# Raw-Bass three-layer max-aggregation GraphSAGE kernel: edge gathers, running-max scan with cross-partition joins, histogram of segment ends, and projections

A Trainium2 kernel in raw Bass, reviewed for correctness before it was run.

## The reference

~~~python
import numpy as np
import jax
import jax.numpy as jnp
def _softmax(x, axis=-1):
    return jax.nn.softmax(x, axis=axis)
def _gelu(x):
    return jax.nn.gelu(x, approximate=True)
def _silu(x):
    return jax.nn.silu(x)
def _sigmoid(x):
    return jax.nn.sigmoid(x)
def _layernorm(x, axis=-1, eps=1e-05):
    m = jnp.mean(x, axis=axis, keepdims=True)
    v = jnp.var(x, axis=axis, keepdims=True)
    return (x - m) / jnp.sqrt(v + eps)
def _scatter_add(tgt, idx, src, axis=0):
    return tgt.at[idx].add(src)
def _segment_sum(src, seg, n):
    return jax.ops.segment_sum(src, seg, n)
kernel_name = 'mk_gnn_preln_d1_gnn_r16_14283c'
def setup_inputs(seed: int=0):
    np.random.seed(seed)
    _w = jnp.asarray
    def _rec_inputs():
        import jax
        import jax.numpy as jnp
        _gk = jax.random.key(seed)
        x = -0.000202 + 1 * jax.random.normal(jax.random.fold_in(_gk, 1), (6250, 128), jnp.float32)
        src = jax.random.randint(jax.random.fold_in(_gk, 2), (200000,), 0, 6250, jnp.int32)
        dst = jnp.minimum((6250 * jax.random.uniform(jax.random.fold_in(_gk, 3), (200000,)) ** 2.0).astype(jnp.int32), 99999)
        _o = jnp.argsort(dst, stable=True)
        src = src[_o]
        dst = dst[_o]
        return (x, src, dst)
    x, src, dst = _rec_inputs()
    def _L0_gnn_setup():
        import jax, jax.numpy as jnp
        import numpy as np
        N = 3125
        E = 50000
        DIN = 128
        H = 256
        DOUT = 128
        NEG_SLOPE = 0.01
        def _lin(key, din, dout):
            return jax.random.normal(key, (din, dout), jnp.float32) * (1.0 / np.sqrt(din))
        def _sage_conv(x, src, dst, Wl, bl, Wr):
            agg = jax.ops.segment_max(x[src], dst, num_segments=x.shape[0])
            agg = jnp.where(jnp.isfinite(agg), agg, 0.0)
            return agg @ Wl + bl + x @ Wr
        key = jax.random.key(seed)
        ks = jax.random.split(key, 10)
        return {'x': jax.random.normal(ks[0], (N, DIN), jnp.float32), 'edge_index': jax.random.randint(ks[1], (2, E), 0, N, dtype=jnp.int64), 'Wl1': _lin(ks[2], DIN, H), 'bl1': jnp.zeros((H,), jnp.float32), 'Wr1': _lin(ks[3], DIN, H), 'Wl2': _lin(ks[4], H, H), 'bl2': jnp.zeros((H,), jnp.float32), 'Wr2': _lin(ks[5], H, H), 'Wl3': _lin(ks[6], H, DOUT), 'bl3': jnp.zeros((DOUT,), jnp.float32), 'Wr3': _lin(ks[7], H, DOUT)}
    _L0_gnn_all = _L0_gnn_setup()
    _L0_gnn_in = {k: v for k, v in _L0_gnn_all.items() if k in ('Wl1', 'bl1', 'Wr1', 'Wl2', 'bl2', 'Wr2', 'Wl3', 'bl3', 'Wr3')}
    del _L0_gnn_all
    return {'x': x, 'src': src, 'dst': dst, 'L0_gnn_Wl1': _L0_gnn_in['Wl1'], 'L0_gnn_bl1': _L0_gnn_in['bl1'], 'L0_gnn_Wr1': _L0_gnn_in['Wr1'], 'L0_gnn_Wl2': _L0_gnn_in['Wl2'], 'L0_gnn_bl2': _L0_gnn_in['bl2'], 'L0_gnn_Wr2': _L0_gnn_in['Wr2'], 'L0_gnn_Wl3': _L0_gnn_in['Wl3'], 'L0_gnn_bl3': _L0_gnn_in['bl3'], 'L0_gnn_Wr3': _L0_gnn_in['Wr3']}
def reference(x, src, dst, L0_gnn_Wl1, L0_gnn_bl1, L0_gnn_Wr1, L0_gnn_Wl2, L0_gnn_bl2, L0_gnn_Wr2, L0_gnn_Wl3, L0_gnn_bl3, L0_gnn_Wr3):
    import jax
    import jax.numpy as jnp
    def _L0_gnn_ref(x, edge_index, Wl1, bl1, Wr1, Wl2, bl2, Wr2, Wl3, bl3, Wr3):
        import jax, jax.numpy as jnp
        import numpy as np
        N = 3125
        E = 50000
        DIN = 128
        H = 256
        DOUT = 128
        NEG_SLOPE = 0.01
        def _lin(key, din, dout):
            return jax.random.normal(key, (din, dout), jnp.float32) * (1.0 / np.sqrt(din))
        def _sage_conv(x, src, dst, Wl, bl, Wr):
            agg = jax.ops.segment_max(x[src], dst, num_segments=x.shape[0])
            agg = jnp.where(jnp.isfinite(agg), agg, 0.0)
            return agg @ Wl + bl + x @ Wr
        src, dst = (edge_index[0], edge_index[1])
        h = jax.nn.leaky_relu(_sage_conv(x, src, dst, Wl1, bl1, Wr1), NEG_SLOPE)
        h = jax.nn.leaky_relu(_sage_conv(h, src, dst, Wl2, bl2, Wr2), NEG_SLOPE)
        h = jax.nn.leaky_relu(_sage_conv(h, src, dst, Wl3, bl3, Wr3), NEG_SLOPE)
        return h
    edge_index = jnp.stack([src, dst])
    h = jnp.maximum(_layernorm(x, axis=-1), 0.0)
    x = x + _L0_gnn_ref(h, edge_index, L0_gnn_Wl1, L0_gnn_bl1, L0_gnn_Wr1, L0_gnn_Wl2, L0_gnn_bl2, L0_gnn_Wr2, L0_gnn_Wl3, L0_gnn_bl3, L0_gnn_Wr3)
    return x
_drawn_inputs = setup_inputs
def setup_inputs(seed=0):
    import zlib
    import numpy as np
    out = dict(_drawn_inputs(seed))
    spreads = {'L0_gnn_bl1': (0.0, 0.27), 'L0_gnn_bl2': (0.0, 0.1), 'L0_gnn_bl3': (0.0, 0.285)}
    factors = {}
    for name, (base, spread) in spreads.items():
        noise = np.random.default_rng([zlib.crc32(name.encode()), seed]).standard_normal(out[name].shape)
        drawn = base * np.exp(spread * noise) if base else spread * noise
        out[name] = jnp.asarray(drawn.astype(out[name].dtype))
    for name, factor in factors.items():
        out[name] = (out[name] * factor).astype(out[name].dtype)
    return out
~~~

## The kernel

A first version; none has passed the check yet.

The kernel computes the pre-layernorm and three SAGE layers on one core with hand-written semaphores. Sorted edges are split into 128 contiguous runs, gathered into a three-block ring, reduced by a restarting running max and logged to DRAM. A TensorE histogram of `dst` gives the log row at which each node's segment ends. Each layer then joins segments that cross partitions, gathers the end rows, zeroes nodes without edges, and adds the two projections, bias and leaky ReLU, with the residual in the last layer.

~~~python
from contextlib import ExitStack
import concourse.bass as bass
from concourse import mybir
ALU = mybir.AluOpType
ACT = mybir.ActivationFunctionType
AXIS = mybir.AxisListType
F32 = mybir.dt.float32
BF16 = mybir.dt.bfloat16
I32 = mybir.dt.int32
U32 = mybir.dt.uint32
P = 128
LANE_BITS = 7
BLOCKS = 3
BLOCK_COLS = 18
RING_COLS = BLOCKS * BLOCK_COLS
HALF = 5
TAIL_TILES = 2 * HALF
OUT_RING = 5
DMA = 16
LOWEST = -3.4028234663852886e38
SLOPE = 0.01
EPS = 1e-5
NO_NODE = 1 << 20
def gnn_program(nc, x, src, dst, weights, out):
    NODES, F_IN = x.shape
    COLS = src.shape[1]
    TILES = NODES // P
    STEPS = COLS // RING_COLS
    TAIL_STEPS = TILES // TAIL_TILES
    PAIRS = TILES // 2
    assert COLS % RING_COLS == 0 and TILES % TAIL_TILES == 0 and TAIL_TILES % OUT_RING == 0
    assert PAIRS <= STEPS
    shapes = [wl.shape for wl, _, _ in weights]
    F_MAX = max(max(s) for s in shapes)
    KC_MAX = F_MAX // P
    LOG_ROWS = P * COLS + 1
    SCANS_STEP = RING_COLS + 1
    SCANS = STEPS * SCANS_STEP
    STAGED = STEPS * BLOCKS + BLOCKS
    tables = [nc.dram_tensor(f"features_{l}", (NODES, s[0]), F32).ap() for l, s in enumerate(shapes)]
    widths = sorted({s[0] for s in shapes})
    logs = {w: nc.dram_tensor(f"running_max_log_{w}", (LOG_ROWS, w), F32).ap() for w in widths}
    with ExitStack() as ctx:
        def sb(name, shape, dt=F32):
            return ctx.enter_context(nc.sbuf_tensor(name, shape, dt))
        def ps(name, shape, dt=F32):
            return ctx.enter_context(nc.psum_tensor(name, shape, dt))
        def sem(name):
            return ctx.enter_context(nc.semaphore(name))
        ring = sb("ring", [P, RING_COLS * F_MAX])
        second = RING_COLS * F_IN
        x_all = ring[:, 0:TILES * F_IN].rearrange("p (t f) -> p t f", f=F_IN)
        h0_all = ring[:, second:second + TILES * F_IN].rearrange("p (t f) -> p t f", f=F_IN)
        HOT = P + TILES
        HOT_WORDS = RING_COLS * HOT // 2
        assert second >= TILES * F_IN and second + max(TILES * F_IN, HOT_WORDS) <= RING_COLS * F_MAX
        hot = ring[:, second:second + HOT_WORDS].bitcast(BF16).rearrange("p (c h) -> p c h", h=HOT)
        own = sb("own", [P, TILES * F_MAX])
        src_t = sb("src_t", [P, COLS + RING_COLS], I32)
        dst_t = sb("dst_t", [P, COLS], I32)
        restart = sb("restart", [P, COLS])
        dst_lane = sb("dst_lane", [P, COLS], BF16)
        dst_tile = sb("dst_tile", [P, COLS], BF16)
        index_stage = sb("index_stage", [P, BLOCKS, BLOCK_COLS], I32)
        end_row = sb("end_row", [P, TILES + TAIL_TILES], I32)
        end_stage = sb("end_stage", [P, 2, HALF], I32)
        wl_sb, wr_sb, b_sb = [], [], []
        for l, (k, n) in enumerate(shapes):
            wl_sb.append(sb(f"wl{l}", [P, k // P, n]))
            wr_sb.append(sb(f"wr{l}", [P, k // P, n]))
            b_sb.append(sb(f"b{l}", [1, n]))
        lane_i = sb("lane_i", [P, P], I32)
        lane = sb("lane", [P, P])
        lane_bf = sb("lane_bf", [P, P], BF16)
        part_i = sb("part_i", [P, 2], I32)
        part = sb("part", [P, 2])
        ident = sb("ident", [P, P])
        upper = sb("upper", [P, P])
        ones = sb("ones", [P, P])
        prev_last = sb("prev_last", [P, 1], I32)
        cols = sb("cols", [P, 8])
        patch_row = sb("patch_row", [P, 1], I32)
        diag = sb("diag", [P, 2, P])
        join_row = sb("join_row", [P, 2, P])
        stats = sb("stats", [P, TAIL_TILES, 6])
        mean_var = sb("mean_var", [P, TILES, 2])
        std = sb("std", [P, TILES])
        rstd = sb("rstd", [P, TILES])
        shift = sb("shift", [P, TILES])
        eps = sb("eps", [P, 1])
        count = sb("count", [P, TILES])
        total = sb("total", [P, TILES])
        empty_row = sb("empty_row", [1, F_MAX])
        no_hot = sb("no_hot", [P, HOT], BF16)
        upto = sb("upto", [P, TILES])
        ends = sb("ends", [P, TILES])
        zero_tiles = sb("zero_tiles", [P, TILES])
        h_in = [sb(f"h_in{b}", [P, F_MAX]) for b in range(2)]
        h_turned = [sb(f"h_turned{b}", [P, KC_MAX, P]) for b in range(2)]
        agg = [sb(f"agg{b}", [P, KC_MAX * P]) for b in range(2)]
        finite = [sb(f"finite{b}", [P, KC_MAX * P], I32) for b in range(2)]
        z_sum = [sb(f"z_sum{b}", [P, F_MAX]) for b in range(2)]
        h_out = [sb(f"h_out{b}", [P, F_MAX]) for b in range(OUT_RING)]
        carry = sb("carry", [P, F_MAX])
        carry_scan = sb("carry_scan", [P, KC_MAX, P])
        incoming = sb("incoming", [P, KC_MAX, P])
        patch = sb("patch", [P, F_MAX])
        hist_ps = ps("hist_ps", [P, 512])
        turn_ps = [ps(f"turn_ps{b}", [P, 512]) for b in range(2)]
        mm_ps = [ps(f"mm_ps{b}", [P, 512]) for b in range(2)]
        carry_ps = ps("carry_ps", [P, 512])
        back_ps = ps("back_ps", [P, 512])
        x_loaded = [sem(f"x_loaded{s}") for s in range(TAIL_STEPS)]
        edges_loaded, weights_loaded = sem("edges_loaded"), sem("weights_loaded")
        iota_done, const_done, prep_done = sem("iota_done"), sem("const_done"), sem("prep_done")
        stats_done, var_done, std_done, norm_ready = (
            sem("stats_done"), sem("var_done"), sem("std_done"), sem("norm_ready"))
        h0_done, h0_stored, empty_stored = sem("h0_done"), sem("h0_stored"), sem("empty_stored")
        join_diag, join_spread = sem("join_diag"), sem("join_spread")
        index_staged = sem("index_staged")
        landed = [sem(f"landed{b}") for b in range(BLOCKS)]
        scan_done = sem("scan_done")
        logged = [sem(f"logged{b}") for b in range(BLOCKS)]
        hot_ready, hot_used = sem("hot_ready"), [sem(f"hot_used{b}") for b in range(BLOCKS)]
        count_ready, count_spread, ends_step = sem("count_ready"), sem("count_spread"), sem("ends_step")
        in_loaded = [sem(f"in_loaded{b}") for b in range(2)]
        in_turned, in_copied, own_mm, own_done = (
            sem("in_turned"), sem("in_copied"), sem("own_mm"), sem("own_done"))
        carry_turned, join_step, incoming_ready, incoming_turned = (
            sem("carry_turned"), sem("join_step"), sem("incoming_ready"), sem("incoming_turned"))
        patch_landed, patched, patch_stored = sem("patch_landed"), sem("patched"), sem("patch_stored")
        end_staged = sem("end_staged")
        end_landed = [sem(f"end_landed{k}") for k in range(TAIL_TILES)]
        agg_turned, mask_done, agg_done = sem("agg_turned"), sem("mask_done"), sem("agg_done")
        z_ready, sum_done, act_done, h_done = (
            sem("z_ready"), sem("sum_done"), sem("act_done"), sem("h_done"))
        h_stored = [sem(f"h_stored{b}") for b in range(OUT_RING)]
        residual_loaded = sem("residual_loaded")
        LAYERS = len(shapes)
        CONSTS = 15
        PREP = 14
        ENDS = 6
        N_WEIGHTS = 3 * LAYERS * DMA
        PER_OUT = TILES // OUT_RING * DMA
        def log_block(l, step, b):
            w = shapes[l][0]
            body = logs[w][0:P * COLS, :].rearrange("(p c) f -> p (c f)", p=P)
            return body[:, bass.ds((step * BLOCKS + b) * (BLOCK_COLS * w), BLOCK_COLS * w)]
        block = ctx.enter_context(nc.Block())
        @block.gpsimd
        def _(pool):
            pool.iota(lane_i[:, :], [[1, P]], base=0, channel_multiplier=0).then_inc(iota_done, 1)
            pool.iota(part_i[:, 0:1], [[0, 1]], base=0, channel_multiplier=1).then_inc(iota_done, 1)
            pool.iota(part_i[:, 1:2], [[0, 1]], base=0, channel_multiplier=COLS).then_inc(iota_done, 1)
            for l, (w, _n) in enumerate(shapes):
                if l == 0:
                    pool.wait_ge(h0_stored, DMA * TAIL_STEPS)
                else:
                    for b in range(OUT_RING):
                        pool.wait_ge(h_stored[b], PER_OUT * l)
                with pool.Fori(0, STEPS) as i:
                    for b in range(BLOCKS):
                        pool.wait_ge(index_staged, i * BLOCKS + (STAGED * l + b + 1))
                        pool.wait_ge(logged[b], i * DMA + DMA * STEPS * l)
                        for u in range(BLOCK_COLS):
                            c = b * BLOCK_COLS + u
                            pool.wait_ge(iota_done, 3)
                            pool.indirect_dma_start(
                                ring[:, c * w:(c + 1) * w], None, tables[l],
                                bass.IndirectOffsetOnAxis(
                                    ap=index_stage[:, b, u:u + 1].bitcast(U32), axis=0),
                            ).then_inc(landed[b], DMA)
                for b in range(BLOCKS):
                    pool.wait_ge(logged[b], DMA * STEPS * (l + 1))
                pool.wait_ge(prep_done, PREP)
                pool.indirect_dma_start(
                    patch[:, 0:w], None, logs[w],
                    bass.IndirectOffsetOnAxis(ap=patch_row[:, 0:1].bitcast(U32), axis=0),
                ).then_inc(patch_landed, DMA)
                pool.wait_ge(patched, l + 1)
                pool.indirect_dma_start(
                    logs[w], bass.IndirectOffsetOnAxis(ap=patch_row[:, 0:1].bitcast(U32), axis=0),
                    patch[:, 0:w], None,
                ).then_inc(patch_stored, DMA)
                pool.wait_ge(patch_stored, DMA * (l + 1))
                pool.wait_ge(empty_stored, DMA * len(widths))
                with pool.Fori(0, TAIL_STEPS) as i:
                    for k in range(TAIL_TILES):
                        if k % HALF == 0:
                            pool.wait_ge(end_staged, i * 2 + (2 * (TAIL_STEPS + 1) * l + k // HALF + 1))
                        pool.wait_ge(patch_stored, DMA * (l + 1))
                        pool.indirect_dma_start(
                            ring[:, k * w:(k + 1) * w], None, logs[w],
                            bass.IndirectOffsetOnAxis(
                                ap=end_stage[:, k // HALF, k % HALF:k % HALF + 1].bitcast(U32), axis=0),
                        ).then_inc(end_landed[k], DMA)
        @block.vector
        def _(dve):
            dve.memset(ones[:, :], 1.0).then_inc(const_done, 1)
            dve.memset(eps[:, :], EPS).then_inc(const_done, 1)
            dve.memset(zero_tiles[:, :], 0.0).then_inc(const_done, 1)
            dve.memset(src_t[:, COLS:COLS + RING_COLS], 0).then_inc(const_done, 1)
            dve.memset(end_row[:, TILES:TILES + TAIL_TILES], 0).then_inc(const_done, 1)
            dve.memset(incoming[:, :, :], LOWEST).then_inc(const_done, 1)
            dve.memset(carry[:, :], 0.0).then_inc(const_done, 1)
            dve.memset(empty_row[:, :], float("-inf")).then_inc(const_done, 1)
            dve.memset(no_hot[:, :], 0.0).then_inc(const_done, 1)
            dve.memset(prev_last[0:1, :], -1).then_inc(const_done, 1)
            dve.wait_ge(iota_done, 3)
            dve.tensor_copy(lane[:, :], lane_i[:, :]).then_inc(const_done, 1)
            dve.tensor_copy(lane_bf[:, :], lane_i[:, :]).then_inc(const_done, 1)
            dve.tensor_copy(part[:, :], part_i[:, :]).then_inc(const_done, 1)
            dve.wait_ge(const_done, 13)
            dve.tensor_scalar(ident[:, :], lane[:, :], part[:, 0:1], None, ALU.is_equal).then_inc(const_done, 1)
            dve.tensor_scalar(upper[:, :], lane[:, :], part[:, 0:1], None, ALU.is_ge).then_inc(const_done, 1)
            for s in range(TAIL_STEPS):
                dve.wait_ge(x_loaded[s], DMA)
                if s:
                    dve.wait_ge(var_done, TAIL_TILES * s)
                for k in range(TAIL_TILES):
                    dve.bn_stats(stats[:, k, :], x_all[:, s * TAIL_TILES + k, :]).then_inc(stats_done, 1)
                dve.wait_ge(stats_done, TAIL_TILES * (s + 1))
                for k in range(TAIL_TILES):
                    dve.bn_aggr(mean_var[:, s * TAIL_TILES + k, :], stats[:, k, :]).then_inc(var_done, 1)
                t = slice(s * TAIL_TILES, (s + 1) * TAIL_TILES)
                dve.wait_ge(std_done, s + 1)
                dve.reciprocal(rstd[:, t], std[:, t]).then_inc(norm_ready, 1)
                dve.wait_ge(norm_ready, 2 * s + 1)
                dve.scalar_tensor_tensor(out=shift[:, t], in0=mean_var[:, t, 0], scalar=-1.0,
                                         in1=rstd[:, t], op0=ALU.mult, op1=ALU.mult).then_inc(norm_ready, 1)
            dve.wait_ge(edges_loaded, 3 * DMA)
            dve.tensor_scalar(restart[:, :].bitcast(I32), dst_t[:, :], P - 1, None,
                              ALU.bitwise_and).then_inc(prep_done, 1)
            dve.wait_ge(prep_done, 1)
            dve.tensor_copy(dst_lane[:, :], restart[:, :].bitcast(I32)).then_inc(prep_done, 1)
            dve.wait_ge(prep_done, 2)
            dve.tensor_scalar(restart[:, :].bitcast(I32), dst_t[:, :], LANE_BITS, None,
                              ALU.arith_shift_right).then_inc(prep_done, 1)
            dve.wait_ge(prep_done, 3)
            dve.tensor_copy(dst_tile[:, :], restart[:, :].bitcast(I32)).then_inc(prep_done, 1)
            dve.tensor_copy(cols[:, 0:1], dst_t[:, 0:1]).then_inc(prep_done, 1)
            dve.wait_ge(prep_done, 5)
            dve.tensor_scalar(restart[:, :], dst_t[:, :], cols[:, 0:1], None, ALU.is_equal).then_inc(prep_done, 1)
            dve.tensor_tensor(cols[:, 2:3], dst_t[:, 0:1], prev_last[:, :], ALU.is_equal).then_inc(prep_done, 1)
            dve.wait_ge(prep_done, 7)
            dve.tensor_reduce(cols[:, 1:2], restart[:, :], AXIS.X, ALU.add).then_inc(prep_done, 1)
            dve.wait_ge(prep_done, 8)
            dve.tensor_scalar(cols[:, 4:5], cols[:, 1:2], part[:, 1:2], -1.0, ALU.add, ALU.add).then_inc(prep_done, 1)
            dve.scalar_tensor_tensor(out=cols[:, 3:4], in0=cols[:, 1:2], scalar=float(COLS),
                                     in1=cols[:, 2:3], op0=ALU.is_equal, op1=ALU.mult).then_inc(prep_done, 1)
            dve.tensor_tensor(restart[:, 1:COLS], dst_t[:, 1:COLS], dst_t[:, 0:COLS - 1],
                              ALU.not_equal).then_inc(prep_done, 1)
            dve.wait_ge(prep_done, 11)
            dve.tensor_copy(patch_row[:, :], cols[:, 4:5]).then_inc(prep_done, 1)
            dve.tensor_scalar(restart[:, 1:COLS], restart[:, 1:COLS], LOWEST, None, ALU.mult).then_inc(prep_done, 1)
            dve.memset(restart[:, 0:1], LOWEST).then_inc(prep_done, 1)
            dve.tensor_scalar(diag[:, 0, :], ident[:, :], cols[:, 2:3], None, ALU.mult).then_inc(join_diag, 1)
            dve.tensor_scalar(diag[:, 1, :], ident[:, :], cols[:, 3:4], None, ALU.mult).then_inc(join_diag, 1)
            dve.wait_ge(join_spread, 1)
            dve.tensor_scalar(join_row[:, :, :].rearrange("p a b -> p (a b)"), carry_ps[:, 0:2 * P],
                              -LOWEST, LOWEST, ALU.mult, ALU.add).then_inc(join_diag, 1)
            for l, (w, n) in enumerate(shapes):
                kc = w // P
                dve.wait_ge(const_done, CONSTS)
                if l:
                    dve.wait_ge(index_staged, STAGED * l)
                for b in range(BLOCKS):
                    dve.tensor_copy(index_stage[:, b, :], src_t[:, b * BLOCK_COLS:(b + 1) * BLOCK_COLS]
                                    ).then_inc(index_staged, 1)
                with dve.Fori(0, STEPS) as i:
                    for b in range(BLOCKS):
                        dve.wait_ge(landed[b], i * (DMA * BLOCK_COLS) + DMA * BLOCK_COLS * (STEPS * l + 1))
                        dve.wait_ge(edges_loaded, 3 * DMA)
                        dve.tensor_copy(
                            index_stage[:, b, :],
                            src_t[:, bass.ds(i * RING_COLS + (RING_COLS + b * BLOCK_COLS), BLOCK_COLS)],
                        ).then_inc(index_staged, 1)
                        if l == 0:
                            dve.wait_ge(hot_used[b], i)
                        for u in range(BLOCK_COLS):
                            c = b * BLOCK_COLS + u
                            here = ring[:, c * w:(c + 1) * w]
                            before = ring[:, (c - 1) * w:c * w] if c else carry[:, 0:w]
                            dve.wait_ge(scan_done, i * SCANS_STEP + (SCANS * l + c))
                            dve.scalar_tensor_tensor(
                                out=here, in0=before, scalar=restart[:, bass.ds(i * RING_COLS + c, 1)],
                                in1=here, op0=ALU.add, op1=ALU.max).then_inc(scan_done, 1)
                            if l == 0:
                                dve.tensor_scalar(hot[:, c, 0:P], lane_bf[:, :],
                                                  dst_lane[:, bass.ds(i * RING_COLS + c, 1)], None,
                                                  ALU.is_equal).then_inc(hot_ready, 1)
                                dve.tensor_scalar(hot[:, c, P:HOT], lane_bf[:, 0:TILES],
                                                  dst_tile[:, bass.ds(i * RING_COLS + c, 1)], None,
                                                  ALU.is_equal).then_inc(hot_ready, 1)
                    dve.wait_ge(scan_done, i * SCANS_STEP + (SCANS * l + RING_COLS))
                    dve.tensor_copy(carry[:, 0:w], ring[:, (RING_COLS - 1) * w:RING_COLS * w]
                                    ).then_inc(scan_done, 1)
                if l == 0:
                    dve.wait_ge(count_ready, 1)
                    dve.tensor_copy(count[:, :], hist_ps[:, 0:TILES]).then_inc(ends_step, 1)
                    dve.wait_ge(count_spread, 1)
                    dve.tensor_copy(total[:, :], hist_ps[:, TILES:2 * TILES]).then_inc(ends_step, 1)
                    dve.wait_ge(ends_step, 2)
                    dve.tensor_tensor_scan(upto[:, :], total[:, :], zero_tiles[:, :], 0.0,
                                           ALU.add, ALU.add).then_inc(ends_step, 1)
                    dve.wait_ge(ends_step, 3)
                    dve.tensor_tensor(total[:, :], upto[:, :], total[:, :], ALU.subtract).then_inc(ends_step, 1)
                    dve.wait_ge(ends_step, 4)
                    dve.scalar_tensor_tensor(out=ends[:, :], in0=hist_ps[:, 0:TILES],
                                             scalar=-float(1 + P * COLS), in1=total[:, :],
                                             op0=ALU.add, op1=ALU.add).then_inc(ends_step, 1)
                    dve.wait_ge(ends_step, 5)
                    dve.scalar_tensor_tensor(out=upto[:, :], in0=count[:, :], scalar=0.0,
                                             in1=ends[:, :], op0=ALU.is_gt, op1=ALU.mult).then_inc(ends_step, 1)
                    dve.wait_ge(ends_step, 6)
                    dve.tensor_scalar(end_row[:, 0:TILES], upto[:, :], float(P * COLS), None,
                                      ALU.add).then_inc(ends_step, 1)
                dve.wait_ge(carry_turned, l + 1)
                dve.wait_ge(join_diag, 3)
                for c in range(kc):
                    dve.tensor_tensor_scan(carry_scan[:, c, :], join_row[:, 1, :],
                                           carry_ps[:, c * P:(c + 1) * P], 0.0,
                                           ALU.add, ALU.max).then_inc(join_step, 1)
                for c in range(kc):
                    before = sum(s[0] for s in shapes[:l]) // P
                    dve.wait_ge(join_step, before + c + 1)
                    dve.tensor_tensor(incoming[:, c, 1:P], carry_scan[:, c, 0:P - 1],
                                      join_row[:, 0, 1:P], ALU.add).then_inc(incoming_ready, 1)
                dve.wait_ge(incoming_turned, l + 1)
                dve.wait_ge(patch_landed, DMA * (l + 1))
                dve.tensor_tensor(patch[:, 0:w], patch[:, 0:w], back_ps[:, 0:w], ALU.max).then_inc(patched, 1)
                def stage_ends(half, first):
                    return dve.tensor_copy(end_stage[:, half, :], end_row[:, first]).then_inc(end_staged, 1)
                dve.wait_ge(ends_step, ENDS)
                if l:
                    dve.wait_ge(end_staged, 2 * (TAIL_STEPS + 1) * l)
                stage_ends(0, slice(0, HALF))
                stage_ends(1, slice(HALF, TAIL_TILES))
                def guard(i, k):
                    b = k % 2
                    dve.wait_ge(agg_turned, i * TAIL_TILES + (TILES * l + k + 1))
                    dve.tensor_scalar(finite[b][:, 0:w], turn_ps[b][:, 0:w], 0.0, 0.0,
                                      ALU.mult, ALU.is_equal).then_inc(mask_done, 1)
                    dve.memset(agg[b][:, 0:w], 0.0).then_inc(mask_done, 1)
                    dve.wait_ge(mask_done, i * (2 * TAIL_TILES) + 2 * (TILES * l + k + 1))
                    dve.wait_ge(prep_done, PREP)
                    dve.copy_predicated(agg[b][:, 0:w], finite[b][:, 0:w], turn_ps[b][:, 0:w]
                                        ).then_inc(agg_done, 1)
                def finish(i, k):
                    b, o = k % 2, k % OUT_RING
                    dve.wait_ge(z_ready, i * TAIL_TILES + (TILES * l + k + 1))
                    dve.tensor_tensor(z_sum[b][:, 0:n], mm_ps[b][:, 0:n],
                                      own[:, bass.ds(i * (TAIL_TILES * n) + k * n, n)],
                                      ALU.add).then_inc(sum_done, 1)
                    dve.wait_ge(h_stored[o], i * (TAIL_TILES // OUT_RING * DMA)
                                + (PER_OUT * l + k // OUT_RING * DMA))
                    dve.wait_ge(sum_done, i * TAIL_TILES + (TILES * l + k + 1))
                    made = dve.scalar_tensor_tensor(out=h_out[o][:, 0:n], in0=z_sum[b][:, 0:n],
                                                    scalar=SLOPE, in1=z_sum[b][:, 0:n],
                                                    op0=ALU.mult, op1=ALU.max)
                    if l < LAYERS - 1:
                        made.then_inc(h_done, 1)
                    else:
                        made.then_inc(act_done, 1)
                        dve.wait_ge(act_done, i * TAIL_TILES + (k + 1))
                        dve.tensor_tensor(h_out[o][:, 0:n], h_out[o][:, 0:n],
                                          own[:, bass.ds(i * (TAIL_TILES * n) + (TILES * n + k * n), n)],
                                          ALU.add).then_inc(h_done, 1)
                dve.wait_ge(own_done, TILES * (l + 1))
                if l == LAYERS - 1:
                    dve.wait_ge(residual_loaded, DMA)
                with dve.Fori(0, TAIL_STEPS) as i:
                    for k in range(TAIL_TILES):
                        guard(i, k)
                        if k % HALF == HALF - 1:
                            dve.wait_ge(ends_step, ENDS)
                            stage_ends(k // HALF, bass.ds(i * TAIL_TILES + (TAIL_TILES + k + 1 - HALF), HALF))
                        if k:
                            finish(i, k - 1)
                    finish(i, TAIL_TILES - 1)
        @block.tensor
        def _(pe):
            pe.wait_ge(join_diag, 2)
            for f in range(2):
                mm = pe.matmul(carry_ps[:, f * P:(f + 1) * P], ones[:, :], diag[:, f, :],
                               start=True, stop=True)
            mm.then_inc(join_spread, 1)
            pe.wait_ge(weights_loaded, N_WEIGHTS)
            for l, (w, n) in enumerate(shapes):
                kc = w // P
                def own_pair(j):
                    for p in range(2):
                        pe.wait_ge(in_loaded[p], j * DMA + DMA * (PAIRS * l + 1))
                        for c in range(kc):
                            turn = pe.transpose(turn_ps[p][:, c * P:(c + 1) * P],
                                                h_in[p][:, c * P:(c + 1) * P], ident[:, :])
                        turn.then_inc(in_turned, 1)
                        pe.wait_ge(in_copied, j * 2 + (TILES * l + p + 1))
                        for c in range(kc):
                            pe.matmul(mm_ps[p][:, 0:n], h_turned[p][:, c, :], wr_sb[l][:, c, :],
                                      start=(c == 0), stop=False)
                        pe.matmul(mm_ps[p][:, 0:n], ones[0:1, :], b_sb[l][:, :],
                                  start=False, stop=True).then_inc(own_mm, 1)
                def histogram(i):
                    for b in range(BLOCKS):
                        pe.wait_ge(hot_ready, i * (2 * RING_COLS) + 2 * (b + 1) * BLOCK_COLS)
                        for u in range(BLOCK_COLS):
                            c = b * BLOCK_COLS + u
                            mm = pe.matmul(hist_ps[:, 0:TILES], hot[:, c, 0:P], hot[:, c, P:HOT],
                                           start=False, stop=False, skip_group_check=True)
                        mm.then_inc(hot_used[b], 1)
                if l == 0:
                    pe.wait_ge(const_done, CONSTS)
                    pe.matmul(hist_ps[:, 0:TILES], no_hot[:, 0:P], no_hot[:, P:HOT],
                              start=True, stop=False, skip_group_check=True)
                    with pe.Fori(0, PAIRS) as i:
                        histogram(i)
                        own_pair(i)
                    if STEPS > PAIRS:
                        with pe.Fori(PAIRS, STEPS) as i:
                            histogram(i)
                    pe.matmul(hist_ps[:, 0:TILES], no_hot[:, 0:P], no_hot[:, P:HOT],
                              start=False, stop=True, skip_group_check=True).then_inc(count_ready, 1)
                    pe.wait_ge(ends_step, 1)
                    pe.matmul(hist_ps[:, 0:TILES], upper[:, :], count[:, :], start=True, stop=True)
                    pe.matmul(hist_ps[:, TILES:2 * TILES], ones[:, :], count[:, :],
                              start=True, stop=True).then_inc(count_spread, 1)
                else:
                    with pe.Fori(0, PAIRS) as i:
                        own_pair(i)
                pe.wait_ge(scan_done, SCANS * (l + 1))
                for c in range(kc):
                    turn = pe.transpose(carry_ps[:, c * P:(c + 1) * P], carry[:, c * P:(c + 1) * P],
                                        ident[:, :])
                turn.then_inc(carry_turned, 1)
                pe.wait_ge(incoming_ready, sum(s[0] for s in shapes[:l + 1]) // P)
                for c in range(kc):
                    turn = pe.transpose(back_ps[:, c * P:(c + 1) * P], incoming[:, c, :], ident[:, :])
                turn.then_inc(incoming_turned, 1)
                def turn_agg(i, k):
                    pe.wait_ge(end_landed[k], i * DMA + DMA * (TAIL_STEPS * l + 1))
                    for c in range(kc):
                        turn = pe.transpose(turn_ps[k % 2][:, c * P:(c + 1) * P],
                                            ring[:, k * w + c * P:k * w + (c + 1) * P], ident[:, :])
                    turn.then_inc(agg_turned, 1)
                def project(i, k):
                    pe.wait_ge(agg_done, i * TAIL_TILES + (TILES * l + k + 1))
                    for c in range(kc):
                        mm = pe.matmul(mm_ps[k % 2][:, 0:n], agg[k % 2][:, c * P:(c + 1) * P],
                                       wl_sb[l][:, c, :], start=(c == 0), stop=(c == kc - 1))
                    mm.then_inc(z_ready, 1)
                pe.wait_ge(own_done, TILES * (l + 1))
                with pe.Fori(0, TAIL_STEPS) as i:
                    for k in range(TAIL_TILES):
                        turn_agg(i, k)
                        if k:
                            project(i, k - 1)
                    project(i, TAIL_TILES - 1)
        @block.scalar
        def _(act):
            for l, (wl, bl, wr) in enumerate(weights):
                act.dma_start(wr_sb[l][:, :, :], wr.rearrange("(c p) n -> p c n", p=P)).then_inc(weights_loaded, DMA)
                act.dma_start(wl_sb[l][:, :, :], wl.rearrange("(c p) n -> p c n", p=P)).then_inc(weights_loaded, DMA)
                act.dma_start(b_sb[l][:, :], bl.rearrange("(a n) -> a n", a=1)).then_inc(weights_loaded, DMA)
            act.wait_ge(const_done, CONSTS)
            for s in range(TAIL_STEPS):
                t = slice(s * TAIL_TILES, (s + 1) * TAIL_TILES)
                act.wait_ge(var_done, TAIL_TILES * (s + 1))
                nc.scalar.activation(std[:, t], mean_var[:, t, 1], ACT.Sqrt, bias=eps[:, 0:1]).then_inc(std_done, 1)
                act.wait_ge(norm_ready, 2 * (s + 1))
                for k in range(s * TAIL_TILES, (s + 1) * TAIL_TILES):
                    nc.scalar.activation(h0_all[:, k, :], x_all[:, k, :], ACT.Relu, bias=shift[:, k:k + 1],
                                         scale=rstd[:, k:k + 1]).then_inc(h0_done, 1)
            for l, (w, n) in enumerate(shapes):
                if l == 0:
                    act.wait_ge(h0_stored, DMA * TAIL_STEPS)
                else:
                    for b in range(OUT_RING):
                        act.wait_ge(h_stored[b], PER_OUT * l)
                if l == LAYERS - 1:
                    act.dma_start(own[:, TILES * n:TILES * (n + F_IN)].rearrange("p (t f) -> p t f", f=F_IN),
                                  x.rearrange("(t p) f -> p t f", p=P)).then_inc(residual_loaded, DMA)
                def load(tile, p):
                    act.dma_start(h_in[p][:, 0:w], tables[l][bass.ds(tile * P, P), :]).then_inc(in_loaded[p], DMA)
                def copy_pair(j, more):
                    for p in range(2):
                        act.wait_ge(in_turned, j * 2 + (TILES * l + p + 1))
                        nc.scalar.activation(h_turned[p][:, :, :].rearrange("p c m -> p (c m)")[:, 0:w],
                                             turn_ps[p][:, 0:w], ACT.Copy).then_inc(in_copied, 1)
                        if more:
                            load(j * 2 + (p + 2), p)
                        act.wait_ge(own_mm, j * 2 + (TILES * l + p + 1))
                        act.wait_ge(weights_loaded, N_WEIGHTS)
                        nc.scalar.activation(own[:, bass.ds(j * (2 * n) + p * n, n)], mm_ps[p][:, 0:n],
                                             ACT.Copy).then_inc(own_done, 1)
                load(0, 0)
                load(1, 1)
                with act.Fori(0, PAIRS - 1) as j:
                    copy_pair(j, True)
                copy_pair(PAIRS - 1, False)
        @block.sync
        def _(sp):
            x_rows = x.rearrange("(t p) f -> p t f", p=P)
            h0_rows = tables[0].rearrange("(t p) f -> p t f", p=P)
            for s in range(TAIL_STEPS):
                t = slice(s * TAIL_TILES, (s + 1) * TAIL_TILES)
                sp.dma_start(x_all[:, t, :], x_rows[:, t, :]).then_inc(x_loaded[s], DMA)
            sp.dma_start(dst_t[:, :], dst).then_inc(edges_loaded, DMA)
            sp.dma_start(src_t[:, 0:COLS], src).then_inc(edges_loaded, DMA)
            sp.wait_ge(const_done, CONSTS)
            with nc.allow_non_contiguous_dma(reason="one word of each partition's run of edges"):
                sp.dma_start(prev_last[1:P, :], dst[0:P - 1, COLS - 1:COLS]).then_inc(edges_loaded, DMA)
            for w in widths:
                sp.dma_start(logs[w][P * COLS:LOG_ROWS, :], empty_row[:, 0:w]).then_inc(empty_stored, DMA)
            for s in range(TAIL_STEPS):
                t = slice(s * TAIL_TILES, (s + 1) * TAIL_TILES)
                sp.wait_ge(h0_done, TAIL_TILES * (s + 1))
                sp.dma_start(h0_rows[:, t, :], h0_all[:, t, :]).then_inc(h0_stored, DMA)
            for l, (w, n) in enumerate(shapes):
                with sp.Fori(0, STEPS) as i:
                    for b in range(BLOCKS):
                        sp.wait_ge(scan_done, i * SCANS_STEP + (SCANS * l + (b + 1) * BLOCK_COLS + 1))
                        c = b * BLOCK_COLS
                        sp.dma_start(log_block(l, i, b), ring[:, c * w:(c + BLOCK_COLS) * w]).then_inc(logged[b], DMA)
                made = tables[l + 1] if l < LAYERS - 1 else out
                with sp.Fori(0, TAIL_STEPS) as i:
                    for k in range(TAIL_TILES):
                        sp.wait_ge(h_done, i * TAIL_TILES + (TILES * l + k + 1))
                        sp.dma_start(made[bass.ds(i * (TAIL_TILES * P) + k * P, P), :],
                                     h_out[k % OUT_RING][:, 0:n]).then_inc(h_stored[k % OUT_RING], DMA)
            for b in range(OUT_RING):
                sp.wait_ge(h_stored[b], PER_OUT * LAYERS)
def kernel(**inputs):
    import numpy as np
    import concourse.bacc as bacc
    from concourse.bass_utils import run_bass_kernel_spmd
    x = np.ascontiguousarray(inputs["x"])
    nodes, features = x.shape
    edges = inputs["src"].shape[0]
    group = P * TAIL_TILES
    rows = -(-nodes // group) * group
    cols = -(-edges // (P * RING_COLS)) * RING_COLS
    def filled(a, size, fill):
        whole = np.full(size, fill, a.dtype)
        whole[:a.shape[0]] = a
        return whole.reshape(P, -1)
    x_rows = np.zeros((rows, features), x.dtype)
    x_rows[:nodes] = x
    arrays = {
        "x": x_rows,
        "src": filled(np.asarray(inputs["src"]), P * cols, 0),
        "dst": filled(np.asarray(inputs["dst"]), P * cols, NO_NODE),
    }
    layers = [f"L0_gnn_{part}{l}" for l in (1, 2, 3) for part in ("Wl", "bl", "Wr")]
    for name in layers:
        arrays[name] = np.ascontiguousarray(inputs[name])
    nc = bacc.Bacc("TRN2", target_bir_lowering=False, num_devices=1)
    given = {
        name: nc.dram_tensor(name, a.shape, mybir.dt.from_np(a.dtype), kind="ExternalInput").ap()
        for name, a in arrays.items()
    }
    out = nc.dram_tensor("out", (rows, arrays["L0_gnn_Wl3"].shape[1]), F32, kind="ExternalOutput").ap()
    weights = [tuple(given[name] for name in layers[3 * l:3 * l + 3]) for l in range(3)]
    gnn_program(nc, given["x"], given["src"], given["dst"], weights, out)
    r = run_bass_kernel_spmd(nc, [arrays], core_ids=[0])
    return r.results[0]["out"][:nodes]
~~~

## The check

The check is the build for the chip, then a run in the instruction-level simulator with its race detector on. The run must end, and the outputs must be finite and agree with the reference within bounds. The ways it can end:

A. it passes
B. a data race: two accesses to the same memory (SBUF, PSUM or DRAM) that nothing orders, a PSUM bank conflict among them
C. a semaphore race: a wait that different increments can meet, or an increment or clear that is not ordered with a wait and can change what the wait sees
D. deadlock or hang: instructions wait on each other for ever, whether the build finds the cycle, the simulator stops, or the run times out
E. NaN or inf turns up in an output or on the way
F. wrong values: finite, but they differ from the reference by more than the check allows
G. a read of memory that was never written or still holds another tile's data, or an access out of bounds
H. the build refuses the kernel: no space, an operand or instruction that the hardware rules do not allow, or a check of the builder such as low-precision accumulation
I. the chip stops the program with an error

## The review, before the run

Sizes: 6400 padded nodes, TILES=50, TAIL_STEPS=5, PAIRS=25, COLS=1566, STEPS=29, SCANS=1595, STAGED=90. SBUF comes to roughly 165 KiB per partition. PSUM uses seven banks, and there are about 71 semaphores. The largest semaphore value is `landed`, at 16·18·29·3 = 25056.

**Ring and gathers.** Safe.
- Pool waits for `logged[b]` of the previous trip.
- SP logs block b only after `(b + 1) * BLOCK_COLS + 1` scans, so the next block's first scan, or the carry copy, has already read the block's last column.
- `index_stage` is rewritten only after all 18 gathers of its block have landed. Staging gives 3 + 29·3 = 90 per layer.
- The last staging reads the zeroed pad of `src_t`.

**Overlays in `ring`.** Safe.
- `x_all` is [0, 6400), `h0_all` [6912, 13312) and `hot` [6912, 11718).
- The layer-0 ring ends at 6912.
- Pool's wait on `h0_stored` orders the reuse. `hot_used[b] >= i` guards each rewrite of `hot`.

**Own projection.** Safe. ACT and PE alternate through `in_turned`, `in_copied` and `own_mm`. PE's next write of `mm_ps[p]` follows an `in_copied` that ACT issues after copying the old value out. This relies on in-order completion within ACT.

**Tail.** Safe.
- `project(k)` waits for `agg_done(k)`, which DVE issues after `finish(k-2)`, so `mm_ps`, `agg` and `turn_ps` alternate correctly.
- `end_staged` advances 12 per layer, matching Pool's waits. `end_row` is read up to column 60, its exact width.
- `h_stored[o]` has one DMA in flight at a time.

**Counted constants.** CONSTS=15 and PREP=14 are right. `ENDS = 6` is one short, because seven DVE instructions increment `ends_step` and the seventh writes `end_row`. Staging is still ordered after that write: a later DVE instruction raises `incoming_ready`, PE answers with `incoming_turned`, and DVE waits for it. `restart` (prep 13 and 14) is covered in the same way through `join_diag` and `join_spread`. Both arguments need completion in order on the Vector queue.

**DRAM log.** Pool waits on `empty_stored` only after the patch gather and scatter. Those touch rows count + p·COLS − 1, always below P·COLS, while the empty row is P·COLS. No byte is shared.

**Indices and numerics.**
- Padding edges have lane 0 but tile 8192, which matches no column, so they add no count.
- Node 0 has about 2500 edges, more than one partition's run. The `cols[:, 3:4]` chain handles full rows.
- Positions up to 200448 are exact in fp32, and lanes and tiles are exact in bf16.
- LOWEST + value stays LOWEST, and join flags map to 0 or LOWEST without overflow.
- Patch rows are unique per partition, so the scatter has no duplicates.

**Infinity.** Padding nodes 6250..6399 gather the `float("-inf")` row. In tile 48, rows 106..127 are −inf while rows 0..105 are real nodes, and the tile crosses `pe.transpose` before `guard` masks it. If the transpose moves data unchanged, as the PSUM page of the Trainium skill suggests by saying transposes write the input dtype uncast, the mask works: −inf·0 is not equal to 0. If it were evaluated as a plain product with the identity, 0·(−inf) would turn the whole tile to NaN. The mask would then zero real aggregates. A simulator that refuses any inf in flight would stop at the memset itself.

**Hang.** No cycle found. PE's own pairs depend only on ACT, the histogram only on DVE, and every tail wait points backwards.

The place of least trust is the `-inf` empty row through `turn_agg`, followed by the placement of the `empty_stored` wait. Bit-moving transposes and byte-accurate tracking close both.

Chances: A 37%, B 17%, C 3%, D 3%, E 17%, F 11%, G 2%, H 9%, I 1%.

Forecast: A.

## The result

The version produced NaN or inf.

~~~text
NonfiniteError: empty_row has 128 nonfinite elements, 100%
~~~

## The repair

A later version passed the same check. Against the failing version:

~~~diff
--- before.py
+++ after.py
@@ -18,6 +18,7 @@
 OUT_RING = 5
 DMA = 16
 LOWEST = -3.4028234663852886e38
+TOP_EXPONENT = 0x7F000000
 SLOPE = 0.01
 EPS = 1e-5
 NO_NODE = 1 << 20
@@ -117,7 +118,7 @@
             sem("stats_done"), sem("var_done"), sem("std_done"), sem("norm_ready"))
         h0_done, h0_stored, empty_stored = sem("h0_done"), sem("h0_stored"), sem("empty_stored")
         join_diag, join_spread = sem("join_diag"), sem("join_spread")
-        index_staged = sem("index_staged")
+        index_staged, gathers_open = sem("index_staged"), sem("gathers_open")
         landed = [sem(f"landed{b}") for b in range(BLOCKS)]
         scan_done = sem("scan_done")
         logged = [sem(f"logged{b}") for b in range(BLOCKS)]
@@ -162,9 +163,9 @@
                     for b in range(BLOCKS):
                         pool.wait_ge(index_staged, i * BLOCKS + (STAGED * l + b + 1))
                         pool.wait_ge(logged[b], i * DMA + DMA * STEPS * l)
+                        pool.sem_inc(gathers_open, 1)
                         for u in range(BLOCK_COLS):
                             c = b * BLOCK_COLS + u
-                            pool.wait_ge(iota_done, 3)
                             pool.indirect_dma_start(
                                 ring[:, c * w:(c + 1) * w], None, tables[l],
                                 bass.IndirectOffsetOnAxis(
@@ -188,7 +189,7 @@
                     for k in range(TAIL_TILES):
                         if k % HALF == 0:
                             pool.wait_ge(end_staged, i * 2 + (2 * (TAIL_STEPS + 1) * l + k // HALF + 1))
-                        pool.wait_ge(patch_stored, DMA * (l + 1))
+                            pool.sem_inc(gathers_open, 1)
                         pool.indirect_dma_start(
                             ring[:, k * w:(k + 1) * w], None, logs[w],
                             bass.IndirectOffsetOnAxis(
@@ -203,7 +204,7 @@
             dve.memset(end_row[:, TILES:TILES + TAIL_TILES], 0).then_inc(const_done, 1)
             dve.memset(incoming[:, :, :], LOWEST).then_inc(const_done, 1)
             dve.memset(carry[:, :], 0.0).then_inc(const_done, 1)
-            dve.memset(empty_row[:, :], float("-inf")).then_inc(const_done, 1)
+            dve.memset(empty_row[:, :], LOWEST).then_inc(const_done, 1)
             dve.memset(no_hot[:, :], 0.0).then_inc(const_done, 1)
             dve.memset(prev_last[0:1, :], -1).then_inc(const_done, 1)
             dve.wait_ge(iota_done, 3)
@@ -339,8 +340,8 @@
                 def guard(i, k):
                     b = k % 2
                     dve.wait_ge(agg_turned, i * TAIL_TILES + (TILES * l + k + 1))
-                    dve.tensor_scalar(finite[b][:, 0:w], turn_ps[b][:, 0:w], 0.0, 0.0,
-                                      ALU.mult, ALU.is_equal).then_inc(mask_done, 1)
+                    dve.tensor_scalar(finite[b][:, 0:w], turn_ps[b][:, 0:w].bitcast(I32), TOP_EXPONENT,
+                                      TOP_EXPONENT, ALU.bitwise_and, ALU.bitwise_xor).then_inc(mask_done, 1)
                     dve.memset(agg[b][:, 0:w], 0.0).then_inc(mask_done, 1)
                     dve.wait_ge(mask_done, i * (2 * TAIL_TILES) + 2 * (TILES * l + k + 1))
                     dve.wait_ge(prep_done, PREP)
~~~

## Which parts matter

Each of these was run through the same check:

- the repair without its part at lines 165 to 167 (from `for u in range(BLOCK_COLS):`) of the failing version: passed the check
- the repair without its part at lines 191 to 191 (from `pool.wait_ge(patch_stored, DMA * (l + 1))`) of the failing version: passed the check
- only the part of the repair at lines 206 to 206 (from `dve.memset(empty_row[:, :], float("-inf")).then_inc(const_done, 1)`) of the failing version: produced NaN or inf ("NonfiniteError: mm_ps0 has 1606 nonfinite elements, 4.901123046875%")
- the repair without its part at lines 342 to 343 (from `dve.tensor_scalar(finite[b][:, 0:w], turn_ps[b][:, 0:w], 0.0, 0.0,`) of the failing version: produced NaN or inf ("NonfiniteError: mm_ps0 has 1606 nonfinite elements, 4.901123046875%")
- only the part of the repair at lines 21 to 21 (from `SLOPE = 0.01`) of the failing version: produced NaN or inf, as before
- only the part of the repair at lines 120 to 120 (from `index_staged = sem("index_staged")`) of the failing version: produced NaN or inf, as before

## Why

The fault is the marker for a node without edges: `dve.memset(empty_row[:, :], float("-inf"))`. The kernel means to carry −inf from there to a DRAM log row, into the ring, through `pe.transpose`, and to drop it in `guard`. The check refuses nonfinite data on the way as well as in the output, so the run ends before any gather of that row.

The count shows where. `empty_row` is `[1, F_MAX]` with `F_MAX` = 256, so the memset writes 256 elements. The message reports 128, at 100%. That is `empty_row[:, 0:w]` for w = 128, the first entry of the sorted `widths`. The width fits the first source read of `sp.dma_start(logs[w][P * COLS:LOG_ROWS, :], empty_row[:, 0:w])`, not the write. That the tool fires at this read is inferred from the number.

Two changes remove the failure. The first writes `LOWEST` into `empty_row`. It is not enough, because the old mask tests `turn_ps * 0.0 == 0.0`. For −inf the product is NaN and the test is false. For `LOWEST` the product is −0 and the test is true, so `copy_predicated` puts `LOWEST` into `agg`.

The run with that line alone shows what follows: "mm_ps0 has 1606 nonfinite elements, 4.901123046875%". That share is of 32768 = 128·256 elements, and 1606 = 22·73. Tile 48 starts at node 6144, so its rows 106 to 127 are 22 padding rows. Tile 48 is i = 4, k = 8, hence buffer 0. Each of these rows projects to `LOWEST` times a column sum of `Wl`, which overflows where the sum exceeds about 1 in magnitude. Layer 0's sums have spread near 1, so about 81 of 256 columns are expected; 73 fits.

The second change replaces the mask by bits: AND with 0x7F000000, then XOR with the same. `LOWEST` is 0xFF7FFFFF, so the AND gives 0x7F000000 and the XOR gives 0. The node keeps the zero from the memset. Any magnitude below 2^127, zero included, gives a nonzero mask and is copied. The repair without this part fails with the same `mm_ps0` message. Line 21 only defines the constant; alone it changes nothing.

The pair is a cure in the arithmetic: no inf enters DRAM, the ring or a transpose, and no sentinel reaches a projection. The new mask also stops −inf, but keeping −inf with it would still meet the same DMA read (not run).

The rest has nothing to do with the fault. No wait in the diff uses `gathers_open`. The repair without lines 165 to 167 passed, and without line 191 passed. Declaring the semaphore alone failed as before. Dropping all three semaphore parts together is not run.

The evidence does not settle whether the −inf version would have given correct outputs with the nonfinite check off, because the run stopped before any transpose of that row.

## On a chip

Nothing shown settles harm on a chip, since the failing run stopped at a checker's message. The Trainium skill's page "TensorE: Matmul & The Clock Gate" describes a transpose as `in.T @ identity` in a transpose mode; if −inf were multiplied there by the identity's zeros, tile 48 would become NaN and the old mask would zero its 106 real nodes. If the mode moves the bits unchanged and the Vector engine gives NaN for −inf·0, the old mask would have worked.

## The review in hindsight

The review found the right line and put 17% on E, but forecast A. It wrote "A simulator that refuses any inf in flight would stop at the memset itself." and then "Bit-moving transposes and byte-accurate tracking close both." The second sentence answers whether the transpose spreads NaN and whether the log rows race. It does not answer the refusal raised in the first, so that suspicion was dropped rather than closed.

The assumption left unchecked was that −inf may exist as long as it is masked before the output. The memset runs on every execution, and the DMA to `logs[w]` follows it unconditionally, so a check on what a DMA reads must meet it whatever the transpose does. Case E as stated covers an inf "on the way", which describes these two lines exactly.

A smaller error is the place. The 128 elements reported fit the first DMA read of width 128; the memset covers 256.

## What to carry to other kernels

Where a check watches data in flight, look for every deliberate inf or NaN constant and follow it to its first reader; masking it later does not help. When an infinite sentinel becomes a finite one, work its bit pattern through every test that recognises it: `x * 0 == 0` rejects −inf and accepts the lowest finite float. An element count in the message, set against slice widths and row counts, can point to the instruction and the tile.
